# A change to a kernel

A Trainium2 kernel in raw Bass. Each change is traced through the code before it is run; then its result is given, and at the end why.

## The inputs

From the reference program:

~~~python
kernel_name = 'mk_adaln_d2_jaxref_r8_9cf02e'
~~~

The reference program's inputs, by name, type and shape:

~~~text
L0_attn_x: float32 [8, 256, 128]
L0_attn_wq: float32 [128, 8, 128]
L0_attn_wk: float32 [128, 8, 128]
L0_attn_wv: float32 [128, 8, 128]
L0_attn_wo: float32 [8, 128, 128]
L0_ffn_q_nw: float32 [255, 128]
L0_ffn_q_nb: float32 [255]
L0_ffn_q_w1: float32 [256, 128, 16]
L0_ffn_q_b1: float32 [256, 16]
L0_ffn_q_w2: float32 [256, 16, 128]
L0_ffn_q_b2: float32 [256, 128]
L0_ffn_k_nw: float32 [255, 128]
L0_ffn_k_nb: float32 [255]
L0_ffn_k_w1: float32 [256, 128, 16]
L0_ffn_k_b1: float32 [256, 16]
L0_ffn_k_w2: float32 [256, 16, 128]
L0_ffn_k_b2: float32 [256, 128]
L0_ffn_v_nw: float32 [255, 128]
L0_ffn_v_nb: float32 [255]
L0_ffn_v_w1: float32 [256, 128, 16]
L0_ffn_v_b1: float32 [256, 16]
L0_ffn_v_w2: float32 [256, 16, 128]
L0_ffn_v_b2: float32 [256, 128]
L0_ffn_f_nw: float32 [255, 128]
L0_ffn_f_nb: float32 [255]
L0_ffn_f_w1: float32 [256, 128, 16]
L0_ffn_f_b1: float32 [256, 16]
L0_ffn_f_w2: float32 [256, 16, 128]
L0_ffn_f_b2: float32 [256, 128]
L0_c: float32 [8, 128]
L0_wmod: float32 [128, 768]
L1_attn_W_in: float32 [128, 512]
L1_attn_conv_w: float32 [256, 4]
L1_attn_conv_b: float32 [256]
L1_attn_W_x: float32 [256, 96]
L1_attn_W_dt: float32 [64, 256]
L1_attn_b_dt: float32 [256]
L1_attn_A_log: float32 [256, 16]
L1_attn_D: float32 [256]
L1_attn_W_out: float32 [256, 128]
L1_ffn_Wqkv: float32 [6, 128, 3072]
L1_ffn_q_scale: float32 [6, 64]
L1_ffn_k_scale: float32 [6, 64]
L1_ffn_Wo: float32 [6, 1024, 128]
L1_ffn_ln_g: float32 [6, 128]
L1_ffn_ln_b: float32 [6, 128]
L1_ffn_W1: float32 [6, 128, 682]
L1_ffn_b1: float32 [6, 682]
L1_ffn_W2: float32 [6, 341, 128]
L1_ffn_b2: float32 [6, 128]
L1_c: float32 [8, 128]
L1_wmod: float32 [128, 768]
~~~

## The kernel

This version passes the check below. Parts that the changes do not touch are left out, as marked.

~~~python
import math
import numpy as np
import concourse.bass as bass
from concourse import mybir
from contextlib import ExitStack
F32 = mybir.dt.float32
BF16 = mybir.dt.bfloat16
ALU = mybir.AluOpType
ACT = mybir.ActivationFunctionType
AX = mybir.AxisListType
NB, T, D = 8, 256, 128
NT = T // 128
H0 = 8
NLEAF, LW, DEPTH = 256, 16, 8
NCH = NLEAF * LW // 128
DI, NS, DTR, KC = 256, 16, 64, 4
# ... lines 17 to 20 left out
BIG = 1e30
LN_EPS = 1e-5
class Count:
    def __init__(self, sem, per, credit=0):
        self.sem, self.per, self.credit = sem, per, credit
    def at(self, it, k, lag=0):
        return it * self.per + (k + self.credit - lag)
# ... lines 28 to 30 left out
        self.filled = [ctx.enter_context(nc.semaphore(f"filled{b}")) for b in range(8)]
        self.drained = [ctx.enter_context(nc.semaphore(f"drained{b}")) for b in range(8)]
# ... lines 33 to 35 left out
        self.banks, self.iterations, self.at = banks, iterations, {}
# ... lines 37 to 42 left out
    def out(self, name):
        return self.banks.ps[:, self.at[name][0], :]
    def free(self, it, name):
        b, _, before = self.at[name]
        return self.banks.drained[b], it * self.nd[b] + (self.banks.base_drained[b] + before + 1)
    def filled(self, it, name):
        b, n, _ = self.at[name]
        return self.banks.filled[b], it * self.nf[b] + (self.banks.base_filled[b] + n)
    def sem_filled(self, name):
        return self.banks.filled[self.at[name][0]]
    def sem_drained(self, name):
        return self.banks.drained[self.at[name][0]]
# ... lines 55 to 58 left out
class Core:
    def __init__(self, nc, ctx, dram):
        self.nc, self.ctx, self.dram = nc, ctx, dram
        self.banks = Banks(nc, ctx)
        self.xT = self.sb(ctx, "xT", [128, NB * T])
        self.mod = [self.sb(ctx, f"mod{i}", [128, 6, NB]) for i in range(2)]
        self.mean_w = self.sb(ctx, "mean_w", [128, 128])
        self.ident = self.sb(ctx, "ident", [128, 128])
# ... lines 67 to 69 left out
    def sb(self, ctx, name, shape, dt=F32):
        return ctx.enter_context(self.nc.sbuf_tensor(name, shape, dt))
    def sem(self, name):
        return self.ctx.enter_context(self.nc.semaphore(name))
EPS_LN, EPS_RMS, EPS_TINY, EPS_HALFLOG, EPS_ONE = range(5)
EPS_VALUES = (LN_EPS, 1e-6, 1e-5, 0.5 * math.log(2.0 ** 16), 1.0)
class Norm:
    def __init__(self, core, jobs, name, cent, sq, rs, centered, squared, scaled):
        self.c, self.jobs, self.name = core, jobs, name
        self.cent, self.sq, self.rs = cent, sq, rs
        self.centered, self.squared, self.scaled = centered, squared, scaled
    def pe_mean(self, pe, it, src):
        pe.wait_ge(*self.jobs.free(it, self.name + "mean"))
        self.c.nc.tensor.matmul(self.jobs.out(self.name + "mean")[:, 0:T], self.c.mean_w[:, :], src,
                                               start=True, stop=True).then_inc(self.jobs.sem_filled(self.name + "mean"), 1)
    def pe_var(self, pe, it, k):
        pe.wait_ge(self.squared.sem, self.squared.at(it, k))
        self.pe_var_ready(pe, it)
    def pe_var_ready(self, pe, it):
        pe.wait_ge(*self.jobs.free(it, self.name + "var"))
        self.c.nc.tensor.matmul(self.jobs.out(self.name + "var")[:, 0:T], self.c.mean_w[:, :],
                                               self.sq[:, :], start=True, stop=True).then_inc(self.jobs.sem_filled(self.name + "var"), 1)
    def dve_center(self, dve, it, src):
        dve.wait_ge(*self.jobs.filled(it, self.name + "mean"))
        self.c.nc.vector.tensor_tensor(self.cent[:, :], src,
                                                         self.jobs.out(self.name + "mean")[:, 0:T],
                                                         ALU.subtract).then_inc(self.jobs.sem_drained(self.name + "mean"), 1)
        dve.drain()
        dve.sem_inc(self.centered.sem, 1)
    def act_square(self, act, it, k=1):
        act.wait_ge(self.centered.sem, self.centered.at(it, k))
        self.c.nc.scalar.activation(self.sq[:, :], self.cent[:, :], ACT.Square).then_inc(self.squared.sem, 1)
    def act_root(self, act, it, k, sample=False):
        self.act_square(act, it, k)
        self.act_rsqrt(act, it, sample)
    def act_rsqrt(self, act, it, sample=False):
# ... lines 106 to 118 left out
        last = nc.scalar.activation(self.rs[:, :], self.rs[:, :], ACT.Exp, scale=-0.5)
        last.then_inc(self.jobs.sem_drained(self.name + "var"), 1)
        act.drain()
        act.sem_inc(self.scaled.sem, 1)
def cols(b):
    return bass.ds(b * T, T)
def spread(ap, n, at=1):
# ... lines 126 to 128 left out
def prepare(core):
    nc, d = core.nc, core.dram
    with ExitStack() as ctx:
        sb = lambda *a: core.sb(ctx, *a)
# ... lines 133 to 136 left out
        loads, ready, silu, have_one = (core.sem(n) for n in ("prep_loads", "prep_consts", "prep_silu", "prep_mod"))
        jobs = Jobs(core.banks, [("mod0", 0, 1), ("mod1", 1, 1)], 1)
        with nc.Block() as block:
            @block.sync
            def _(sp):
                for i in range(2):
                    sp.dma_start(c[:, i, :], d[f"c{i}"]).then_inc(loads, 16)
# ... lines 144 to 149 stand in the diff
                for b in range(8):
                    pool.sem_inc(core.banks.drained[b], 1)
                pool.sem_inc(core.one, 1)
                nc.gpsimd.memset(core.mean_w[:, :], 1.0 / D)
# ... lines 154 to 158 left out
            def _(act):
                act.wait_ge(loads, 96)
                nc.scalar.activation(s[:, :, :], c[:, :, :], ACT.Silu).then_inc(silu, 1)
            @block.tensor
            def _(pe):
                pe.wait_ge(silu, 1)
                for i in range(2):
                    pe.wait_ge(*jobs.free(0, f"mod{i}"))
# ... lines 167 to 169 left out
                    last.then_inc(jobs.sem_filled(f"mod{i}"), 1)
            @block.vector
            def _(dve):
                for i in range(2):
                    m = core.mod[i]
                    dve.wait_ge(*jobs.filled(0, f"mod{i}"))
                    nc.vector.tensor_copy(m[:, :, :].rearrange("p a b -> p (a b)"),
                                                       jobs.out(f"mod{i}")[:, 0:6 * NB]).then_inc(jobs.sem_drained(f"mod{i}"), 1)
# ... lines 178 to 191 left out
def attention0(core):
    nc, d = core.nc, core.dram
    with ExitStack() as ctx:
        sb = lambda *a: core.sb(ctx, *a)
# ... lines 196 to 200 left out
        cent, lsq, lrs = sb("cent0", [128, T]), sb("lsq0", [128, T]), sb("lrs0", [128, T])
        V = sb("V0", [128, NT, H0 * D])
        sq, a, bq, c, rq, qk = (sb(n + "0", [128, 2, 2 * T]) for n in ("sq", "a", "bq", "cq", "rq", "qkn"))
        P = sb("P0", [128, 2, 384])
        rd = sb("rd0", [128, 2, T])
        oT = sb("oT0", [128, H0, T])
        loads = core.sem("l0a_loads")
        S = lambda n, per, credit=0: Count(core.sem("l0a_" + n), per, credit)
        centered, squared, scaled, h_ready = S("centered", 1), S("squared", 1), S("scaled", 1), S("h_ready", 1)
        V_ready, sq_ready, ab_ready, c_ready = S("V_ready", 4), S("sq_ready", H0), S("ab_ready", H0), S("c_ready", H0)
        rq_ready, qkn_ready = S("rq_ready", H0), S("qkn_ready", H0, 2)
        P_ready, P_masked = S("P_ready", H0, 2), S("P_masked", H0)
        rd_ready, o_ready = S("rd_ready", H0), S("o_ready", H0, 2)
        plan = [("mean", 6, 1), ("var", 7, 1)] + [(f"V{j}", j % 4, 1) for j in range(4)]
# ... lines 215 to 224 left out
        jobs = Jobs(core.banks, plan, NB)
        norm = Norm(core, jobs, "", cent, lsq, lrs, centered, squared, scaled)
        x = core.xT
        with nc.Block() as block:
# ... lines 229 to 356 left out
            def _(dve):
# ... lines 358 to 360 left out
                with dve.Fori(0, NB) as b:
# ... lines 362 to 398 left out
                    nc.vector.scalar_tensor_tensor(x[:, cols(b)], jobs.out("WO")[:, 0:T],
                                                                core.mod[0][:, 2, bass.ds(b, 1)], x[:, cols(b)],
                                                                ALU.mult, ALU.add).then_inc(jobs.sem_drained("WO"), 1)
# ... lines 402 to 404 left out
class Routed:
    def __init__(self, core, ctx, nets):
        sb = lambda *a: core.sb(ctx, *a)
# ... lines 408 to 413 left out
        self.b2 = [sb(f"b2_{n}", [128, 2 * D]) for n in nets]
        self.loads = core.sem(f"loads_{nets}")
        self.total = 16 * 6 * len(nets)
    def load(self, core, sp):
        for i, n in enumerate(self.nets):
            for part in ("nw", "nb", "w1", "b1", "w2", "b2"):
                dst = {"nw": self.nw, "nb": self.nb, "w1": self.w1, "b1": self.b1, "w2": self.w2, "b2": self.b2}[part][i]
                sp.dma_start(dst[:, :], core.dram[f"{n}_{part}"]).then_inc(self.loads, 16)
def routed0(core):
    nc, R = core.nc, core.routed
    G = 3 * NT
    NP = NCH // 2
    net_of = lambda i: R if i < 3 else F
# ... lines 427 to 468 stand in the diff
                F.load(core, sp)
            @block.tensor
            def _(pe):
                pe.wait_ge(R.loads, R.total)
                pe.wait_ge(consts.sem, 1)
                pe.sem_inc(hid_used.sem, hid_used.credit)
                def route(b, i, src):
                    pe.wait_ge(*jobs.free(b, f"R{i}"))
                    for t in range(NT):
                        o = jobs.out(f"R{i}")[:, t * NLEAF:(t + 1) * NLEAF]
# ... lines 479 to 495 stand in the diff
                        if p < NP:
                            n = f"H{i}.{p}"
                            pe.wait_ge(*jobs.free(b, n))
                            for c in (2 * p, 2 * p + 1):
# ... lines 500 to 578 stand in the diff
                                                        jobs.out(n)[:, (c % 2) * T:(c % 2 + 1) * T], func,
                                                        bias=net_of(i).b1[i % 3][:, c:c + 1])
# ... lines 581 to 621 stand in the diff
                nc.gpsimd.memset(rows1[:, :], 1.0)
                pool.drain()
                nc.gpsimd.affine_select(out=expand[:, :], in_=expand[:, :], compare_op=ALU.is_ge, fill=0.0, base=0,
# ... lines 625 to 627 left out
                                        pattern=[[-1, 16 * 128]], channel_multiplier=LW)
                pool.drain()
                pool.sem_inc(consts.sem, 1)
# ... lines 631 to 642 stand in the diff
                    nc.vector.tensor_copy(two(pa, 1)[:, :, :, 1], bits[:, 0:g, 0:1])
                    nc.vector.tensor_scalar(two(pa, 1)[:, :, :, 0], bits[:, 0:g, 0:1], -1.0, 1.0, ALU.mult, ALU.add)
                    dve.drain()
                    for lv in range(1, DEPTH):
                        n = 2 ** lv
                        src, dst = path[(lv + 1) % 2][:, 0:g, 0:n], two(path[lv % 2], n)
                        nc.vector.tensor_tensor(dst[:, :, :, 1], src, bits[:, 0:g, n - 1:2 * n - 1], ALU.mult)
# ... lines 650 to 665 stand in the diff
                                                           jobs.out(n)[:, (c % 2) * T:(c % 2 + 1) * T],
                                                           net_of(i).b1[i % 3][:, c:c + 1], 0.0, ALU.add, ALU.max)
# ... lines 668 to 717 stand in the diff
    NG = NS // 2
    with ExitStack() as ctx:
        sb = lambda *a: core.sb(ctx, *a)
        win, wx, wdt, wout = sb("win", [128, 2 * DI]), sb("wx", [128, 2, 96]), sb("wdt", [64, DI]), sb("wout", [128, 2, D])
        cw, cb, bdt = sb("convw", [128, 2, KC]), sb("convb", [128, 2]), sb("bdt", [128, 2])
        A, Dp = sb("A", [128, 2, NS]), sb("Dp", [128, 2])
        sel = sb("sel", [96, 2 * NS * 128])
        h = sb("h2", [128, T])
        cent, lsq, lrs = sb("cent2", [128, T]), sb("lsq2", [128, T]), sb("lrs2", [128, T])
# ... lines 727 to 730 left out
        loads = core.sem("l1a_loads")
        S = lambda n, per, credit=0: Count(core.sem("l1a_" + n), per, credit)
        centered, squared, scaled, h_ready = S("centered", 1), S("squared", 1), S("scaled", 1), S("h_ready", 1)
# ... lines 734 to 738 left out
        plan = [("mean", 6, 1), ("var", 7, 1), ("X0", 6, 1), ("X1", 7, 1), ("XD", 6, 1), ("DT", 7, 1), ("Y0", 0, 1), ("Y1", 1, 1)]
# ... lines 740 to 742 left out
        jobs = Jobs(core.banks, plan, NB)
        norm = Norm(core, jobs, "", cent, lsq, lrs, centered, squared, scaled)
        x = core.xT
        flat = lambda ap: ap.rearrange("p a b -> p (a b)")
        with nc.Block() as block:
            @block.sync
            def _(sp):
# ... lines 750 to 755 left out
            def _(pool):
# ... lines 757 to 761 left out
            def _(pe):
# ... lines 763 to 928 left out
def local1(core):
    nc, d = core.nc, core.dram
    N = L1 * NB
    FC = len(FCH)
    with ExitStack() as ctx:
        sb = lambda *a: core.sb(ctx, *a)
# ... lines 935 to 945 left out
        cent, lsq, lrs = sb("cent3", [128, T]), sb("lsq3", [128, T]), sb("lrs3", [128, T])
# ... lines 947 to 949 left out
        V = sb("V3", [128, NT, H1 * E1])
# ... lines 951 to 956 left out
        mx, sm = sb("mx3", [128, NT, H1]), sb("sm3", [128, NT, H1])
        oT = sb("oT3", [128, H1 // 2, T])
        gl, hid = sb("gl3", [128, FC, T]), sb("hid3", [128, FC, T])
        loads, consts = core.sem("l1f_loads"), core.sem("l1f_consts")
        S = lambda n, per, credit=0: Count(core.sem("l1f_" + n), per, credit)
# ... lines 962 to 1003 left out
        FRONT, MID, LATE = range(3)
        w_loaded = core.sem("l1f_weights")
        front_ok, values_ok, mid_ok, late_ok = (core.sem(f"l1f_{n}_weights") for n in ("front", "values", "mid", "late"))
        pe_steps = core.sem("l1f_pe_steps")
        qk_used, wv_used, wo_used, w1_used, w2_used = (core.sem(f"l1f_{n}_used") for n in ("wqk", "wv", "wo", "w1", "w2"))
        xs_ready, xv_ready, xs2_ready, V_ready = S("xs", 1), S("xv", 1), S("xs2", 1), S("V", NT)
        sq_ready, ab_ready, c_ready, ss_ready, rn_ready = S("sq", 2 * NT), S("ab", 2 * NT), S("c", 2 * NT, 2), S("ss", 2 * NT), S("rn", 2 * NT)
        qn_ready, t_ready = S("qn", 2 * NT, 2), S("turned", 2 * NT, 2 * NT)
        z_ready, e_ready, rs_ready, p_ready, band_ready = (S(n, NT) for n in ("z", "exps", "sums", "p", "band"))
        o_ready, pc_ready, band2_ready = S("o", NT), S("pc", NT), S("band2", NT, 1)
        centered, squared, scaled, xn_ready = S("centered", 1), S("squared", 1), S("scaled", 1), S("xn", 1)
# ... lines 1015 to 1018 left out
        order = (two(MID, "S0", 5, 4) + [(LATE, "mean", 6)] + Z(0, (0, 1, 2, 7)) + [(LATE, "var", 6)] + Tn(MID, 1, (3, 5, 4, 6))
                 + two(MID, "S1", 3, 5) + two(MID, "V0", 4, 6) + two(MID, "V1", 0, 1)
                 + [(LATE, "F0", 2), (LATE, "F1", 7), (LATE, "F2", 4)] + Z(1, (0, 1, 6, 3)) + Tn(FRONT, 0, (5, 2, 7, 4))
                 + two(MID, "O0", 5, 2) + [(LATE, "OUT2", 4)] + two(MID, "O1", 7, 0) + [(MID, "WO", 1)])
        jobs = Jobs(core.banks, [(n, b, 1) for _, n, b in order], N + 2)
        norm = Norm(core, jobs, "", cent, lsq, lrs, centered, squared, scaled)
        heads_view = lambda ap: ap.rearrange("p (h e) -> p h e", e=EH)
        def every_iteration(eng, body):
            body(0, True, False, False)
            body(1, True, True, False)
            with eng.Fori(2, N) as it:
                body(it, True, True, True)
            body(N, False, True, True)
            body(N + 1, False, False, True)
# ... lines 1033 to 1062 left out
                def skip(part, it):
                    pe.drain()
                    for _, n, b in [o for o in order if o[1] in part]:
                        pe.sem_inc(core.banks.filled[b], 1)
                        pe.sem_inc(core.banks.drained[b], 1)
# ... lines 1068 to 1072 left out
                def turn(it, t, step):
                    for y in range(2):
                        pe.wait_ge(qn_ready.sem, qn_ready.at(step, 2 * t + y + 1))
                        for j in range(2):
                            n = f"T{t}.{y}.{j}"
                            pe.wait_ge(*jobs.free(it, n))
                            for i in range(4):
                                src = qn[:, t, y, 8 * j + 2 * i:8 * j + 2 * i + 2, :, :].rearrange("p h s e -> p (h s e)")
                                last = nc.tensor.transpose(jobs.out(n)[:, i * 128:(i + 1) * 128], src, core.ident[:, :])
                            last.then_inc(jobs.sem_filled(n), 1)
# ... lines 1083 to 1318 left out
                def body(it, front, mid, late):
                    m = it - 1
                    if front:
                        rotary_sum(it, 0, 0)
                        unit(it, 0, 0)
                    if mid:
                        by_sum(m, 0)
                    if front:
                        rotary_sum(it, 0, 1)
                        unit(it, 0, 1)
                    if mid:
                        by_sum(m, 1)
                    if front:
                        rotary_sum(it, 1, 0)
                        unit(it, 1, 0)
                        rotary_sum(it, 1, 1)
                        unit(it, 1, 1)
# ... lines 1336 to 1482 left out
        core = Core(nc, ctx, dram)
# ... lines 1484 to 1543 left out
    pairs = np.arange(0, E1, 2, dtype=f)
# ... lines 1545 to 1547 left out
    scale = np.tile((((pairs + f(0.4 * E1)) / f(1.4 * E1))[None, :] ** ((t - T // 2) / f(W // 2))[:, None]).astype(f), 2)
# ... lines 1549 to 1569 left out
~~~

## The check

Each version is built for the chip and then run in the instruction-level simulator with its race detector on. The run must end, and the outputs must be finite and agree with the reference within bounds. A version can fail by a data race, a semaphore race, a deadlock, NaN or inf, wrong values, a read of memory that it has not written, or a refusal by the build. The simulator fills memory that was never written with NaN and refuses most reads of bytes that still belong to an earlier tile.

## Change 1, to the kernel above

~~~diff
--- before.py
+++ after.py
@@ -144,6 +144,7 @@
                     sp.dma_start(wmod[:, i, :], d[f"wmod{i}"]).then_inc(loads, 16)
                 sp.dma_start(core.xT[:, :], d["xT"]).then_inc(loads, 16)
                 sp.dma_start(core.ident[:, :], d["ident"]).then_inc(loads, 16)
+                core.routed.load(core, sp)
                 sp.wait_ge(loads, 96)
             @block.gpsimd
             def _(pool):
@@ -427,42 +428,47 @@
     with ExitStack() as ctx:
         sb = lambda *a: core.sb(ctx, *a)
         F = Routed(core, ctx, "f")
-        h, xn, yT = (sb(n, [128, T]) for n in ("h1", "xn1", "yT1"))
+        h, xn, yT, yf = (sb(n, [128, T]) for n in ("h1", "xn1", "yT1", "yf1"))
         cent, lsq, lrs = sb("cent1", [128, T]), sb("lsq1", [128, T]), sb("lrs1", [128, T])
         rows1 = sb("rows1", [1, 128])
         expand = sb("expand", [128, 16 * 128], BF16)
         bits, pa, pb = (sb(n, [128, G, NLEAF]) for n in ("bits", "path_a", "path_b"))
-        ohT = sb("ohT", [128, 3, 2 * T])
-        mask = sb("leafmask", [128, 3, 2 * T], BF16)
+        pb3 = sb("path_b3", [128, NT, NLEAF])
+        ohT = sb("ohT", [128, 4, 2 * T])
+        mask = sb("leafmask", [128, 4, 2 * T], BF16)
         hid = sb("hid", [128, 4, 2 * T])
         qkv = sb("qkv1", [128, 3, T])
-        V = sb("V1", [128, T])
-        P, PT = sb("P1", [128, NT, T]), sb("PT1", [128, NT, T])
+        P = sb("P1", [128, NT, T])
         mx, sm, rsm = (sb(n, [128, NT]) for n in ("mx1", "sm1", "rsm1"))
         S = lambda n, per, credit=0: Count(core.sem("l0f_" + n), per, credit)
         centered, squared, scaled = S("centered", 2), S("squared", 2), S("scaled", 2)
-        h_ready, xn_ready, oh_ready, mask_ready, oht_ready = S("h_ready", 1), S("xn_ready", 1), S("onehot", 2), S("mask", 4), S("ohT", 4)
+        h_ready, xn_ready, oh_ready, oh3_ready = (S(n, 1) for n in ("h_ready", "xn_ready", "onehot", "onehot3"))
+        mask_ready, oht_ready, mask3_ready, oht3_ready = S("mask", 3), S("ohT", 3), S("mask3", 1), S("ohT3", 1)
         hid_act, hid_dve, hid_used = S("hid_act", 4 * NP // 2), S("hid_dve", 4 * NP // 2), S("hid_used", 4 * NP, 4)
-        qkv_ready, V_ready, mx_ready, e_ready, P_ready, PT_ready, y_ready = (
-            S("qkv", 3), S("V", 1), S("max", 1), S("exps", 1), S("P", 1), S("PT", 1), S("y", 1))
+        qkv_ready, V_ready, mx_ready, e_ready, P_ready, PT_ready, y_ready, yf_ready = (
+            S("qkv", 3), S("V", 1), S("max", 1), S("exps", 1), S("P", 1), S("PT", 1), S("y", 1), S("yf", 1))
         consts = S("consts", 1)
-        plan = [("mean", 6, 1), ("var", 7, 1), ("xmean", 6, 1), ("xvar", 7, 1)]
-        plan += [(f"R{i}", 6 + i % 2, 1) for i in range(3)] + [(f"T{i}", 6 + (i + 1) % 2, 1) for i in range(3)]
-        ring = 0
-        def net_plan(i):
-            nonlocal ring
-            out = [(f"A{i}", 4 + i % 2, 1)]
+        FRONT, MID, LATE = range(3)
+        order, ring = [], 0
+        for i in range(4):
+            order.append((LATE if i == 3 else MID, f"A{i}", 4 + i % 2))
             for p in range(NP):
-                out.append((f"H{i}.{p}", ring % 4, 1))
+                order.append((LATE if i == 3 else MID, f"H{i}.{p}", ring % 4))
                 ring += 1
-            return out
-        for i in range(3):
-            plan += net_plan(i)
-        plan += [("Vt", 6, 1), ("S", 7, 1), ("PT", 6, 1), ("AV", 7, 1), ("R3", 6, 1), ("T3", 7, 1)] + net_plan(3)
-        jobs = Jobs(core.banks, plan, NB)
+        order += [(MID, "Vt", 6), (MID, "S", 7), (FRONT, "mean", 6), (FRONT, "var", 6), (FRONT, "xmean", 7), (MID, "PT", 6),
+                  (FRONT, "xvar", 7), (MID, "AV", 6), (MID, "R3", 7), (FRONT, "R0", 6), (FRONT, "R1", 7), (FRONT, "R2", 6),
+                  (MID, "T3", 7), (FRONT, "T0", 6), (FRONT, "T1", 7), (FRONT, "T2", 6)]
+        jobs = Jobs(core.banks, [(n, b, 1) for _, n, b in order], NB + 2)
         args = (cent, lsq, lrs, centered, squared, scaled)
         norm, xnorm = Norm(core, jobs, "", *args), Norm(core, jobs, "x", *args)
         x = core.xT
+        def every_iteration(eng, body):
+            body(0, True, False, False)
+            body(1, True, True, False)
+            with eng.Fori(2, NB) as it:
+                body(it, True, True, True)
+            body(NB, False, True, True)
+            body(NB + 1, False, False, True)
         with nc.Block() as block:
             @block.sync
             def _(sp):
@@ -479,17 +485,14 @@
                         nc.tensor.matmul(o, src[:, t * 128:(t + 1) * 128], net_of(i).nw[i % 3][:, :], start=True, stop=False)
                         last = nc.tensor.matmul(o, rows1[:, :], net_of(i).nb[i % 3][:, :], start=False, stop=True)
                     last.then_inc(jobs.sem_filled(f"R{i}"), 1)
-                def turn(b, i, g):
+                def turn(b, i, path, g):
                     pe.wait_ge(*jobs.free(b, f"T{i}"))
                     for lt in range(2):
                         for t in range(NT):
                             last = nc.tensor.transpose(jobs.out(f"T{i}")[:, lt * T + t * 128:lt * T + (t + 1) * 128],
-                                                       pb[:, g + t, lt * 128:(lt + 1) * 128], core.ident[:, :])
+                                                       path[:, g + t, lt * 128:(lt + 1) * 128], core.ident[:, :])
                     last.then_inc(jobs.sem_filled(f"T{i}"), 1)
-                def net(b, i, src):
-                    k = i % 3
-                    pe.wait_ge(mask_ready.sem, mask_ready.at(b, i + 1))
-                    pe.wait_ge(oht_ready.sem, oht_ready.at(b, i + 1))
+                def net(b, i, src, between):
                     acc = jobs.out(f"A{i}")[:, 0:T]
                     pe.wait_ge(*jobs.free(b, f"A{i}"))
                     for p in range(NP + 1):
@@ -500,79 +503,127 @@
                                 o = jobs.out(n)[:, (c % 2) * T:(c % 2 + 1) * T]
                                 lt = c // 16
                                 nc.tensor.matmul(o, expand[:, (c % 16) * 128:(c % 16 + 1) * 128],
-                                                 mask[:, k, lt * T:(lt + 1) * T], start=True, stop=False)
+                                                 mask[:, i, lt * T:(lt + 1) * T], start=True, stop=False)
                                 last = nc.tensor.matmul(o, net_of(i).w1[i % 3][:, c * 128:(c + 1) * 128], src[:, :],
                                                         start=False, stop=True)
                             last.then_inc(jobs.sem_filled(n), 1)
                         if p == 0:
                             for lt in range(2):
-                                nc.tensor.matmul(acc, net_of(i).b2[i % 3][:, lt * D:(lt + 1) * D], ohT[:, k, lt * T:(lt + 1) * T],
+                                nc.tensor.matmul(acc, net_of(i).b2[i % 3][:, lt * D:(lt + 1) * D], ohT[:, i, lt * T:(lt + 1) * T],
                                                  start=(lt == 0), stop=False)
                         else:
                             m = p - 1
                             made = hid_act if m % 2 == 0 else hid_dve
-                            pe.wait_ge(made.sem, made.at(b, i * (NP // 2) + m // 2 + 1))
+                            pe.wait_ge(made.sem, made.at(b - 1, i * (NP // 2) + m // 2 + 1))
                             for c in (2 * m, 2 * m + 1):
                                 last = nc.tensor.matmul(acc, net_of(i).w2[i % 3][:, c * D:(c + 1) * D],
                                                         hid[:, m % 4, (c % 2) * T:(c % 2 + 1) * T],
                                                         start=False, stop=(c == NCH - 1))
                             if m < NP - 1:
                                 last.then_inc(hid_used.sem, 1)
+                        between(p)
                     last.then_inc(jobs.sem_filled(f"A{i}"), 1)
                     pe.sem_inc(hid_used.sem, 1)
-                with pe.Fori(0, NB) as b:
-                    norm.pe_mean(pe, b, x[:, cols(b)])
-                    norm.pe_var(pe, b, 1)
-                    pe.wait_ge(h_ready.sem, h_ready.at(b, 1))
-                    xnorm.pe_mean(pe, b, h[:, :])
-                    xnorm.pe_var(pe, b, 2)
-                    pe.wait_ge(xn_ready.sem, xn_ready.at(b, 1))
-                    for i in range(3):
-                        route(b, i, xn)
-                    pe.wait_ge(oh_ready.sem, oh_ready.at(b, 1))
-                    for i in range(3):
-                        turn(b, i, i * NT)
-                    for i in range(3):
-                        net(b, i, xn)
-                    pe.wait_ge(qkv_ready.sem, qkv_ready.at(b, 3))
-                    pe.wait_ge(*jobs.free(b, "Vt"))
-                    for t in range(NT):
-                        last = nc.tensor.transpose(jobs.out("Vt")[:, t * 128:(t + 1) * 128],
-                                                   qkv[:, 2, t * 128:(t + 1) * 128], core.ident[:, :])
-                    last.then_inc(jobs.sem_filled("Vt"), 1)
-                    pe.wait_ge(*jobs.free(b, "S"))
-                    for t in range(NT):
-                        last = nc.tensor.matmul(jobs.out("S")[:, t * T:(t + 1) * T], qkv[:, 0, t * 128:(t + 1) * 128],
-                                                qkv[:, 1, :], start=True, stop=True)
-                    last.then_inc(jobs.sem_filled("S"), 1)
-                    pe.wait_ge(P_ready.sem, P_ready.at(b, 1))
-                    pe.wait_ge(*jobs.free(b, "PT"))
-                    for kt in range(NT):
+                def skip(names):
+                    pe.drain()
+                    for _, n, b in order:
+                        if n in names:
+                            pe.sem_inc(core.banks.filled[b], 1)
+                            pe.sem_inc(core.banks.drained[b], 1)
+                def small(it, front, mid, p):
+                    m = it - 1
+                    for there, at, names in ((mid, 1, ["Vt", "S"]), (front, 2, ["mean"]), (front, 3, ["var"]), (front, 6, ["xmean"]),
+                                             (mid, 7, ["PT"]), (front, 8, ["xvar"]), (mid, 9, ["AV"]), (mid, 11, ["R3"]),
+                                             (front, 12, ["R0", "R1", "R2"]), (mid, NP, ["T3"])):
+                        if p == at and not there:
+                            skip(names)
+                    if mid and p == 1:
+                        pe.wait_ge(qkv_ready.sem, qkv_ready.at(m, 3))
+                        pe.wait_ge(*jobs.free(it, "Vt"))
                         for t in range(NT):
-                            last = nc.tensor.transpose(jobs.out("PT")[:, kt * T + t * 128:kt * T + (t + 1) * 128],
-                                                       P[:, t, kt * 128:(kt + 1) * 128], core.ident[:, :])
-                    last.then_inc(jobs.sem_filled("PT"), 1)
-                    pe.wait_ge(PT_ready.sem, PT_ready.at(b, 1))
-                    pe.wait_ge(V_ready.sem, V_ready.at(b, 1))
-                    pe.wait_ge(*jobs.free(b, "AV"))
-                    for kt in range(NT):
-                        last = nc.tensor.matmul(jobs.out("AV")[:, 0:T], V[:, kt * 128:(kt + 1) * 128], PT[:, kt, :],
-                                                start=(kt == 0), stop=(kt == NT - 1))
-                    last.then_inc(jobs.sem_filled("AV"), 1)
-                    pe.wait_ge(y_ready.sem, y_ready.at(b, 1))
-                    pe.wait_ge(F.loads, F.total)
-                    route(b, 3, yT)
-                    pe.wait_ge(oh_ready.sem, oh_ready.at(b, 2))
-                    turn(b, 3, 0)
-                    net(b, 3, yT)
+                            last = nc.tensor.transpose(jobs.out("Vt")[:, t * 128:(t + 1) * 128],
+                                                       qkv[:, 2, t * 128:(t + 1) * 128], core.ident[:, :])
+                        last.then_inc(jobs.sem_filled("Vt"), 1)
+                        pe.wait_ge(*jobs.free(it, "S"))
+                        for t in range(NT):
+                            last = nc.tensor.matmul(jobs.out("S")[:, t * T:(t + 1) * T], qkv[:, 0, t * 128:(t + 1) * 128],
+                                                    qkv[:, 1, :], start=True, stop=True)
+                        last.then_inc(jobs.sem_filled("S"), 1)
+                    if front and p == 2:
+                        norm.pe_mean(pe, it, x[:, bass.ds(it * T, T)])
+                    if front and p == 3:
+                        pe.wait_ge(squared.sem, squared.at(it, 1))
+                        norm.pe_var_ready(pe, it)
+                    if front and p == 6:
+                        pe.wait_ge(h_ready.sem, h_ready.at(it, 1))
+                        xnorm.pe_mean(pe, it, h[:, :])
+                    if mid and p == 7:
+                        pe.wait_ge(P_ready.sem, P_ready.at(m, 1))
+                        pe.wait_ge(*jobs.free(it, "PT"))
+                        for kt in range(NT):
+                            for t in range(NT):
+                                last = nc.tensor.transpose(jobs.out("PT")[:, kt * T + t * 128:kt * T + (t + 1) * 128],
+                                                           P[:, t, kt * 128:(kt + 1) * 128], core.ident[:, :])
+                        last.then_inc(jobs.sem_filled("PT"), 1)
+                    if front and p == 8:
+                        pe.wait_ge(squared.sem, squared.at(it, 2))
+                        xnorm.pe_var_ready(pe, it)
+                    if mid and p == 9:
+                        pe.wait_ge(PT_ready.sem, PT_ready.at(m, 1))
+                        pe.wait_ge(V_ready.sem, V_ready.at(m, 1))
+                        pe.wait_ge(*jobs.free(it, "AV"))
+                        for kt in range(NT):
+                            last = nc.tensor.matmul(jobs.out("AV")[:, 0:T], qkv[:, 2, kt * 128:(kt + 1) * 128], P[:, kt, :],
+                                                    start=(kt == 0), stop=(kt == NT - 1))
+                        last.then_inc(jobs.sem_filled("AV"), 1)
+                    if mid and p == 11:
+                        pe.wait_ge(y_ready.sem, y_ready.at(m, 1))
+                        pe.wait_ge(F.loads, F.total)
+                        route(it, 3, yT)
+                    if front and p == 12:
+                        pe.wait_ge(xn_ready.sem, xn_ready.at(it, 1))
+                        for i in range(3):
+                            route(it, i, xn)
+                    if p == NP:
+                        if mid:
+                            pe.wait_ge(oh3_ready.sem, oh3_ready.at(m, 1))
+                            turn(it, 3, pb3, 0)
+                        if front:
+                            pe.wait_ge(oh_ready.sem, oh_ready.at(it, 1))
+                            for i in range(3):
+                                turn(it, i, pb, i * NT)
+                        else:
+                            skip(["T0", "T1", "T2"])
+                def body(it, front, mid, late):
+                    if mid:
+                        for i in range(3):
+                            pe.wait_ge(mask_ready.sem, mask_ready.at(it - 1, i + 1))
+                            pe.wait_ge(oht_ready.sem, oht_ready.at(it - 1, i + 1))
+                            net(it, i, xn, lambda p: None)
+                    else:
+                        skip([n for part, n, _ in order if part == MID and n[0] in "AH" and n != "AV"])
+                        if late:
+                            pe.sem_inc(hid_used.sem, 3 * NP)
+                    if late:
+                        pe.wait_ge(mask3_ready.sem, mask3_ready.at(it - 2, 1))
+                        pe.wait_ge(oht3_ready.sem, oht3_ready.at(it - 2, 1))
+                        pe.wait_ge(yf_ready.sem, yf_ready.at(it - 2, 1))
+                        net(it, 3, yf, lambda p: small(it, front, mid, p))
+                    else:
+                        skip([n for part, n, _ in order if part == LATE])
+                        if mid:
+                            pe.sem_inc(hid_used.sem, NP)
+                        for p in range(NP + 1):
+                            small(it, front, mid, p)
+                every_iteration(pe, body)
             @block.scalar
             def _(act):
                 act.wait_ge(R.loads, R.total)
                 act.preload_act_table_set("natural_log_exp_and_others")
-                def hidden(b, i, func, pairs):
+                def hidden(b, i, func, pairs, between=None):
                     for p in pairs:
                         n = f"H{i}.{p}"
-                        act.wait_ge(hid_used.sem, hid_used.at(b, i * NP + p + 1, 4))
+                        act.wait_ge(hid_used.sem, hid_used.at(b - 1, i * NP + p + 1, 4))
                         act.wait_ge(*jobs.filled(b, n))
                         for c in (2 * p, 2 * p + 1):
                             last = nc.scalar.activation(hid[:, p % 4, (c % 2) * T:(c % 2 + 1) * T],
@@ -581,41 +632,76 @@
                         last.then_inc(jobs.sem_drained(n), 1)
                         act.drain()
                         act.sem_inc((hid_act if p % 2 == 0 else hid_dve).sem, 1)
-                with act.Fori(0, NB) as b:
-                    norm.act_root(act, b, 1)
-                    xnorm.act_root(act, b, 2, sample=True)
-                    for i in range(3):
-                        act.wait_ge(*jobs.filled(b, f"T{i}"))
-                        nc.scalar.activation(mask[:, i, :], jobs.out(f"T{i}"), ACT.Copy, scale=BIG, bias=-BIG).then_inc(jobs.sem_drained(f"T{i}"), 1)
+                        if between is not None:
+                            between(p)
+                def small(it, front, mid, p):
+                    m = it - 1
+                    if mid and p == 1:
+                        act.wait_ge(*jobs.filled(it, "Vt"))
+                        nc.scalar.activation(qkv[:, 2, :], jobs.out("Vt")[:, 0:T], ACT.Copy).then_inc(jobs.sem_drained("Vt"), 1)
                         act.drain()
-                        act.sem_inc(mask_ready.sem, 1)
-                    for i in range(3):
-                        hidden(b, i, ACT.Relu, range(0, NP, 2))
-                        act.wait_ge(*jobs.filled(b, f"A{i}"))
-                        nc.scalar.activation(qkv[:, i, :], jobs.out(f"A{i}")[:, 0:T], ACT.Copy).then_inc(jobs.sem_drained(f"A{i}"), 1)
+                        act.sem_inc(V_ready.sem, 1)
+                    if front and p == 2:
+                        norm.act_square(act, it, 1)
+                    if p == 3:
+                        act.preload_act_table_set("natural_log_exp_and_others")
+                    if mid and p == 3:
+                        act.wait_ge(mx_ready.sem, mx_ready.at(m, 1))
+                        for t in range(NT):
+                            last = nc.scalar.activation(P[:, t, :], jobs.out("S")[:, t * T:(t + 1) * T], ACT.Exp,
+                                                        scale=1.0 / math.sqrt(D), bias=mx[:, t:t + 1], accum_out=sm[:, t:t + 1])
+                        last.then_inc(jobs.sem_drained("S"), 1)
                         act.drain()
-                        act.sem_inc(qkv_ready.sem, 1)
-                    act.wait_ge(*jobs.filled(b, "Vt"))
-                    nc.scalar.activation(V[:, :], jobs.out("Vt")[:, 0:T], ACT.Copy).then_inc(jobs.sem_drained("Vt"), 1)
-                    act.drain()
-                    act.sem_inc(V_ready.sem, 1)
-                    act.wait_ge(mx_ready.sem, mx_ready.at(b, 1))
-                    for t in range(NT):
-                        last = nc.scalar.activation(P[:, t, :], jobs.out("S")[:, t * T:(t + 1) * T], ACT.Exp,
-                                                    scale=1.0 / math.sqrt(D), bias=mx[:, t:t + 1], accum_out=sm[:, t:t + 1])
-                    last.then_inc(jobs.sem_drained("S"), 1)
-                    act.drain()
-                    act.sem_inc(e_ready.sem, 1)
-                    act.wait_ge(*jobs.filled(b, "PT"))
-                    nc.scalar.activation(PT[:, :, :].rearrange("p a b -> p (a b)"), jobs.out("PT"), ACT.Copy).then_inc(jobs.sem_drained("PT"), 1)
-                    act.drain()
-                    act.sem_inc(PT_ready.sem, 1)
-                    act.wait_ge(*jobs.filled(b, "T3"))
-                    nc.scalar.activation(mask[:, 0, :], jobs.out("T3"), ACT.Copy, scale=BIG, bias=-BIG).then_inc(jobs.sem_drained("T3"), 1)
-                    act.drain()
-                    act.sem_inc(mask_ready.sem, 1)
-                    act.wait_ge(F.loads, F.total)
-                    hidden(b, 3, ACT.Gelu, range(NP))
+                        act.sem_inc(e_ready.sem, 1)
+                    if front and p == 3:
+                        norm.act_rsqrt(act, it)
+                    if front and p == 7:
+                        xnorm.act_square(act, it, 2)
+                    if mid and p == 7:
+                        act.wait_ge(*jobs.filled(it, "PT"))
+                        nc.scalar.activation(P[:, :, :].rearrange("p a b -> p (a b)"), jobs.out("PT"), ACT.Copy)\
+                            .then_inc(jobs.sem_drained("PT"), 1)
+                        act.drain()
+                        act.sem_inc(PT_ready.sem, 1)
+                    if front and p == 8:
+                        act.preload_act_table_set("natural_log_exp_and_others")
+                        xnorm.act_rsqrt(act, it, sample=True)
+                    if p == NP - 1:
+                        if mid:
+                            act.wait_ge(*jobs.filled(it, "T3"))
+                            nc.scalar.activation(mask[:, 3, :], jobs.out("T3"), ACT.Copy, scale=BIG, bias=-BIG)\
+                                .then_inc(jobs.sem_drained("T3"), 1)
+                            act.drain()
+                            act.sem_inc(mask3_ready.sem, 1)
+                        if front:
+                            for i in range(3):
+                                act.wait_ge(*jobs.filled(it, f"T{i}"))
+                                nc.scalar.activation(mask[:, i, :], jobs.out(f"T{i}"), ACT.Copy, scale=BIG, bias=-BIG)\
+                                    .then_inc(jobs.sem_drained(f"T{i}"), 1)
+                                act.drain()
+                                act.sem_inc(mask_ready.sem, 1)
+                def body(it, front, mid, late):
+                    if mid:
+                        for i in range(3):
+                            hidden(it, i, ACT.Relu, range(0, NP, 2))
+                            act.wait_ge(*jobs.filled(it, f"A{i}"))
+                            nc.scalar.activation(qkv[:, i, :], jobs.out(f"A{i}")[:, 0:T], ACT.Copy)\
+                                .then_inc(jobs.sem_drained(f"A{i}"), 1)
+                            act.drain()
+                            act.sem_inc(qkv_ready.sem, 1)
+                    elif late:
+                        act.sem_inc(hid_act.sem, 3 * NP // 2)
+                        act.sem_inc(hid_dve.sem, 3 * NP // 2)
+                    if late:
+                        act.wait_ge(F.loads, F.total)
+                        hidden(it, 3, ACT.Gelu, range(NP), lambda p: small(it, front, mid, p))
+                    else:
+                        for p in range(NP):
+                            small(it, front, mid, p)
+                        if mid:
+                            act.sem_inc(hid_act.sem, NP // 2)
+                            act.sem_inc(hid_dve.sem, NP // 2)
+                every_iteration(act, body)
             @block.gpsimd
             def _(pool):
                 nc.gpsimd.memset(expand[:, :], 1.0)
@@ -631,12 +717,12 @@
             @block.vector
             def _(dve):
                 dve.wait_ge(R.loads, R.total)
-                def decide(b, ids, g):
+                def decide(b, ids, bits, pa, pb, g):
                     for i in ids:
                         dve.wait_ge(*jobs.filled(b, f"R{i}"))
                         k = (i % 3) * NT
                         nc.vector.tensor_scalar(bits[:, k:k + NT, :].rearrange("p a b -> p (a b)"),
-                                                             jobs.out(f"R{i}"), 0.0, None, ALU.is_gt).then_inc(jobs.sem_drained(f"R{i}"), 1)
+                                                jobs.out(f"R{i}"), 0.0, None, ALU.is_gt).then_inc(jobs.sem_drained(f"R{i}"), 1)
                     dve.drain()
                     path = [pa, pb]
                     two = lambda t, n: t[:, 0:g, 0:2 * n].rearrange("p g (n two) -> p g n two", two=2)
@@ -650,16 +736,13 @@
                         dve.drain()
                         nc.vector.tensor_tensor(dst[:, :, :, 0], src, dst[:, :, :, 1], ALU.subtract)
                         dve.drain()
-                    dve.sem_inc(oh_ready.sem, 1)
-                def onehots(b, i):
-                    dve.wait_ge(mask_ready.sem, mask_ready.at(b, i + 1))
-                    nc.vector.tensor_scalar(ohT[:, i % 3, :], mask[:, i % 3, :], 0.0, None, ALU.is_equal)
-                    dve.drain()
-                    dve.sem_inc(oht_ready.sem, 1)
+                def onehots(i):
+                    nc.vector.tensor_scalar(ohT[:, i, :], mask[:, i, :], 0.0, None, ALU.is_equal)
+                    dve.drain()
                 def hidden(b, i):
                     for p in range(1, NP, 2):
                         n = f"H{i}.{p}"
-                        dve.wait_ge(hid_used.sem, hid_used.at(b, i * NP + p + 1, 4))
+                        dve.wait_ge(hid_used.sem, hid_used.at(b - 1, i * NP + p + 1, 4))
                         dve.wait_ge(*jobs.filled(b, n))
                         for c in (2 * p, 2 * p + 1):
                             last = nc.vector.tensor_scalar(hid[:, p % 4, (c % 2) * T:(c % 2 + 1) * T],
@@ -668,50 +751,76 @@
                         last.then_inc(jobs.sem_drained(n), 1)
                         dve.drain()
                         dve.sem_inc(hid_dve.sem, 1)
-                with dve.Fori(0, NB) as b:
-                    norm.dve_center(dve, b, x[:, cols(b)])
-                    dve.wait_ge(scaled.sem, scaled.at(b, 1))
-                    nc.vector.tensor_tensor(cent[:, :], cent[:, :], lrs[:, :], ALU.mult)
-                    dve.drain()
-                    nc.vector.tensor_scalar(h[:, :], cent[:, :], core.mod[0][:, 4, bass.ds(b, 1)],
-                                            core.mod[0][:, 3, bass.ds(b, 1)], ALU.mult, ALU.add)
-                    dve.drain()
-                    dve.sem_inc(h_ready.sem, 1)
-                    xnorm.dve_center(dve, b, h[:, :])
-                    dve.wait_ge(scaled.sem, scaled.at(b, 2))
-                    nc.vector.tensor_tensor(xn[:, :], cent[:, :], lrs[:, :], ALU.mult)
-                    dve.drain()
-                    dve.sem_inc(xn_ready.sem, 1)
-                    decide(b, range(3), G)
-                    for i in range(3):
-                        onehots(b, i)
-                    for i in range(3):
-                        hidden(b, i)
-                    dve.wait_ge(*jobs.filled(b, "S"))
-                    nc.vector.tensor_reduce(mx[:, :], jobs.out("S").rearrange("p (a b) -> p a b", a=NT), axis=AX.X, op=ALU.max)
-                    dve.drain()
-                    nc.vector.tensor_scalar(mx[:, :], mx[:, :], -1.0 / math.sqrt(D), None, ALU.mult)
-                    dve.drain()
-                    dve.sem_inc(mx_ready.sem, 1)
-                    dve.wait_ge(e_ready.sem, e_ready.at(b, 1))
-                    nc.vector.reciprocal(rsm[:, :], sm[:, :])
-                    dve.drain()
-                    for t in range(NT):
-                        nc.vector.tensor_scalar(P[:, t, :], P[:, t, :], rsm[:, t:t + 1], None, ALU.mult)
-                    dve.drain()
-                    dve.sem_inc(P_ready.sem, 1)
-                    dve.wait_ge(*jobs.filled(b, "AV"))
-                    nc.vector.tensor_tensor(yT[:, :], jobs.out("AV")[:, 0:T], xn[:, :], ALU.add).then_inc(jobs.sem_drained("AV"), 1)
-                    dve.drain()
-                    dve.sem_inc(y_ready.sem, 1)
-                    decide(b, (3,), NT)
-                    onehots(b, 3)
-                    dve.wait_ge(*jobs.filled(b, "A3"))
-                    nc.vector.tensor_tensor(cent[:, :], jobs.out("A3")[:, 0:T], yT[:, :], ALU.add).then_inc(jobs.sem_drained("A3"), 1)
-                    dve.drain()
-                    nc.vector.scalar_tensor_tensor(x[:, cols(b)], cent[:, :], core.mod[0][:, 5, bass.ds(b, 1)],
-                                                   x[:, cols(b)], ALU.mult, ALU.add)
-                    dve.drain()
+                def body(it, front, mid, late):
+                    m = it - 1
+                    if mid:
+                        for i in range(3):
+                            hidden(it, i)
+                        dve.wait_ge(*jobs.filled(it, "S"))
+                        nc.vector.tensor_reduce(mx[:, :], jobs.out("S").rearrange("p (a b) -> p a b", a=NT), axis=AX.X, op=ALU.max)
+                        dve.drain()
+                        nc.vector.tensor_scalar(mx[:, :], mx[:, :], -1.0 / math.sqrt(D), None, ALU.mult)
+                        dve.drain()
+                        dve.sem_inc(mx_ready.sem, 1)
+                    if front:
+                        xb = x[:, bass.ds(it * T, T)]
+                        norm.dve_center(dve, it, xb)
+                    if mid:
+                        dve.wait_ge(e_ready.sem, e_ready.at(m, 1))
+                        nc.vector.reciprocal(rsm[:, :], sm[:, :])
+                        dve.drain()
+                        for t in range(NT):
+                            nc.vector.tensor_scalar(P[:, t, :], P[:, t, :], rsm[:, t:t + 1], None, ALU.mult)
+                        dve.drain()
+                        dve.sem_inc(P_ready.sem, 1)
+                    if front:
+                        dve.wait_ge(scaled.sem, scaled.at(it, 1))
+                        nc.vector.tensor_tensor(cent[:, :], cent[:, :], lrs[:, :], ALU.mult)
+                        dve.drain()
+                        nc.vector.tensor_scalar(h[:, :], cent[:, :], core.mod[0][:, 4, bass.ds(it, 1)],
+                                                core.mod[0][:, 3, bass.ds(it, 1)], ALU.mult, ALU.add)
+                        dve.drain()
+                        dve.sem_inc(h_ready.sem, 1)
+                        xnorm.dve_center(dve, it, h[:, :])
+                    if mid:
+                        dve.wait_ge(*jobs.filled(it, "AV"))
+                        nc.vector.tensor_tensor(yT[:, :], jobs.out("AV")[:, 0:T], xn[:, :], ALU.add)\
+                            .then_inc(jobs.sem_drained("AV"), 1)
+                        dve.drain()
+                        dve.sem_inc(y_ready.sem, 1)
+                    if front:
+                        dve.wait_ge(scaled.sem, scaled.at(it, 2))
+                        nc.vector.tensor_tensor(xn[:, :], cent[:, :], lrs[:, :], ALU.mult)
+                        dve.drain()
+                        dve.sem_inc(xn_ready.sem, 1)
+                    if mid:
+                        decide(it, (3,), bits, pa, pb3, NT)
+                        dve.sem_inc(oh3_ready.sem, 1)
+                    if front:
+                        decide(it, range(3), bits, pa, pb, G)
+                        dve.sem_inc(oh_ready.sem, 1)
+                    if late:
+                        b = it - 2
+                        dve.wait_ge(*jobs.filled(it, "A3"))
+                        nc.vector.tensor_tensor(lsq[:, :], jobs.out("A3")[:, 0:T], yf[:, :], ALU.add)\
+                            .then_inc(jobs.sem_drained("A3"), 1)
+                        dve.drain()
+                        xb = x[:, bass.ds(b * T, T)]
+                        nc.vector.scalar_tensor_tensor(xb, lsq[:, :], core.mod[0][:, 5, bass.ds(b, 1)], xb, ALU.mult, ALU.add)
+                        dve.drain()
+                    if front:
+                        for i in range(3):
+                            dve.wait_ge(mask_ready.sem, mask_ready.at(it, i + 1))
+                            onehots(i)
+                            dve.sem_inc(oht_ready.sem, 1)
+                    if mid:
+                        nc.vector.tensor_copy(yf[:, :], yT[:, :])
+                        dve.drain()
+                        dve.sem_inc(yf_ready.sem, 1)
+                        dve.wait_ge(mask3_ready.sem, mask3_ready.at(m, 1))
+                        onehots(3)
+                        dve.sem_inc(oht3_ready.sem, 1)
+                every_iteration(dve, body)
         jobs.close()
 def mamba1(core):
     nc, d = core.nc, core.dram
~~~

### Trace

1. The diff in order.
- `prepare`, sync: adds `core.routed.load(core, sp)` before `sp.wait_ge(loads, 96)`. It writes all of R's weight tiles and raises `R.loads`.
- `routed0`, tiles: adds `yf` and `pb3`, widens `ohT` and `mask` to 4, drops `V` and `PT`.
- Semaphores: splits `oh3`, `mask3`, `oht3`, adds `yf`.
- Plan: reordered into FRONT/MID/LATE, `NB + 2` iterations.
- PE, ACT, DVE: bodies pipelined; net 3 trails by one iteration, with `small` woven in.

2. Jobs per bank. Bank 6 in the plan: Vt, mean, var, PT, AV, R0, R2, T0, T2. PE's `small` fires p=1 Vt, 2 mean, 3 var, 7 PT, 9 AV, 12 R0/R2, 16 T0/T2: equal. Bank 7: S, xmean, xvar, R3, R1, T3, T1 against p=1, 6, 8, 11, 12, 16, 16: equal. Banks 0-3 follow `ring`; A uses 4 and 5.

3. Can `skip` let a bank be reused early? It raises `drained` by 1 without waiting, e.g. at it=0 p=7 (PT) while ACT may still read var. The next real wait, R0's `free`, demands every earlier drain of bank 6, var included, so one missing drain holds it. `pe.drain()` precedes the increments, so earlier fills are counted first.

4. `hid_used`: 64 per batch plus 4 credit; NP=16. At it=1, three nets give 48 and `pe.sem_inc(hid_used.sem, NP)` gives 16, total 68. ACT at it=2 first waits `at(1, 1, 4)` = 65. Through it=8 the total is 516. At it=9 PE adds 48, giving 564; net 3 waits 561 first. These agree.

5. `hid_act`/`hid_dve`: 32 per batch. it=1 yields 24 each from the nets, then ACT adds 8. Does ACT's add to `hid_dve` mix with DVE's? ACT reaches it after `Vt` is filled, which PE does after its nets consumed every DVE increment. Later, net 3's ACT increments follow H3 fills, again after those nets. At it=9 ACT adds 24 and needs 8*32+25; these agree.

6. Deadlock in a middle trip (it=2). PE p=1 needs `qkv_ready`, posted before ACT's `hidden(it, 3, ...)`. ACT p=2 waits `centered`, which needs PE's mean at p=2. PE p=3 needs that square; ACT p=3 needs `mx` and then var. PE p=6 needs `h_ready`, reached after DVE's `P` scaling. PE p=7 PT, ACT p=7, PE p=8 xvar, ACT p=8, PE p=9 AV, p=11 R3, p=12 R0-R2 follow. R1 on bank 7 needs R3 drained by `decide(it, (3,), ...)`, after DVE's `xn`. T1 needs T3 drained, which ACT does at p=15. PE's p=16 matmuls need only hidden 15, posted before that. No cycle appears.

7. Buffer reuse.
- `xn`: rewritten after `scaled(it, 2)`, past PE's nets; DVE's own `yT` read comes earlier with a drain.
- `yf` and `ohT[3]`: rewritten after A3 is filled, so net 3 has finished reading.
- `mask[3]`: rewritten after T3, emitted at p=16, past the last H3.
- `lsq` as a temporary: written after A3, past PE's xvar.
- `P` as PT: copied after the transposes fill; AV waits `PT_ready`. `qkv[:, 2]` as V is written after Vt and read after `V_ready`.
- `pb3`: DVE waits `mask3_ready` before the next `decide`.

8. Space, in bytes, assuming the omitted Routed shapes: R+F about 4*35968 = 143872; routed0 57880; core about 9620. The sum is near 211372 against about 208 KiB usable. It fits on that estimate; omitted shapes keep it from being exact. The extra over the old version is 3072.

9. Now the added load. R's tiles need a load in the earlier passing version too, because PE executes `pe.wait_ge(R.loads, R.total)`, with `R.total` = 16*6*3 = 288. Where was it? The old `prepare` sync body is printed whole and has none; `routed0` sync issues `F.load(core, sp)`. So it lies in omitted lines between or outside these, most plausibly attention0's sync. The diff removes no such line: the hunks run from 144 (offset +1) directly to 427 (offset still +1). The earlier call therefore survives.

10. With both, 18 transfers are issued twice into the same tiles, and `R.loads` climbs toward 576 while readers still wait for 288. Is the first batch finished before the second begins? `sp.wait_ge(loads, 96)` covers the six prep transfers only, on another semaphore. No printed wait on `R.loads` stands between them. The Trainium skill's DMA page states that two DMAs through the same engine and queue are not ordered in their writes, and that the completion semaphore is the available order. So two writes of `w1`, `w2` and the rest are unordered.

11. Does the reader's wait close it? A wait for 288 may be met by a mix of both batches, so PE's reads of `net_of(i).w1` may also overlap a second write. That is a semaphore ambiguity as well, but it is met later, in routed0. The values are identical, so wrong numbers are not expected. Whether `core.routed` exists when `prepare` runs is in omitted lines.

12. Weighing. The pipeline itself closes in every place tried. The strongest fault is the repeated load: overlapping DMA writes with no order come first, ahead of the ambiguous 288. The uncertainty is that the surviving first load is inferred rather than printed. Forecast: a data race reported on R's weight tiles.

Verdict before the run: it fails with a data race (chance of passing: 36 in 100).

### Result

The version failed with a data race.

~~~text
RaceCondition: Single-core race (core 0)
WRITE(nw_q) without proper synchronization with prior op WRITE(nw_q) that updates loads_qkv to 16, but this WRITE only waited on loads_qkv >= 0. Both are SDMA packets (numbered per (queue, engine) ring, over the whole run, in the order their producers registered them): prior is packets on HWDGE queue of SP (qSPDynamicHW) engines 0,1,2,3,4,5,6,7,8,9,10,11,12,13,14,15 (#6 on engine 0); current is packets on HWDGE queue of SP (qSPDynamicHW) engines 0,1,2,3,4,5,6,7,8,9,10,11,12,13,14,15 (#34 on engine 0): same ring (engine 0), but no packet from #6 up to (not including) #34 carries DMB or WB, and  [cut]
Prior Instruction I-58 :  SP DMACopy out=[dt.float32@nw_q_set:[[256, 128], [1, 256]]] in=[dt.float32@in_q_nw_set:[[256, 128], [1, 256]]] queue=qSPDynamicHW mode=Copy oob_is_err=True cce_op=AluOpType.bypass single_packet=False ant_dge_precooked=True  update:S[loads_qkv]+=16
Current Instruction I-190 :  SP DMACopy out=[dt.float32@nw_q_set:[[256, 128], [1, 256]]] in=[dt.float32@in_q_nw_set:[[256, 128], [1, 256]]] queue=qSPDynamicHW mode=Copy oob_is_err=True cce_op=AluOpType.bypass single_packet=False ant_dge_precooked=True  update:S[loads_qkv]+=16
~~~

## Trying a fix

Steps 9 and 10 found it: the message's prior WRITE(nw_q), I-58, is likely the call added in `prepare`, and I-190 the surviving unprinted one. The current write waited only on `loads_qkv` >= 0. The tail is cut. The repair is to leave one load; the added line duplicates it.

~~~diff
--- before.py
+++ after.py
@@ -145,5 +145,4 @@
                 sp.dma_start(core.xT[:, :], d["xT"]).then_inc(loads, 16)
                 sp.dma_start(core.ident[:, :], d["ident"]).then_inc(loads, 16)
-                core.routed.load(core, sp)
                 sp.wait_ge(loads, 96)
             @block.gpsimd
~~~

With a single load of 18 transfers, `R.loads` ends at exactly `R.total` = 288 and each weight tile has one writer. No buffer or count of the pipeline changes. The risk is a second fault in the pipelined bodies of `routed0`, which the run never reached; steps 3 to 7 found their counts and reuse closed. An unprinted load that differs from the expected one is a smaller risk. Chance of passing: 88 in 100.

The patched version passed the check.

The run confirms that the added call was one side of the race and that the pipelined bodies pass; the patched version was not run on a chip. The patch cures the fault, adding no order. It gives up one part of the change: starting R's load in `prepare`. Deleting the surviving call instead would likely mend it too, but its place is in left-out lines, so the try could only infer it.

## Why change 1 failed

The deciding rule, in the message and on the Trainium skill's DMA page alike, is that sharing a ring does not order two DMA writes; a wait on the first one's completion does. Before the change each weight tile had one write, and a full `R.total` meant that everything had landed.

Chip harm is unclear: both copies carry the same bytes, so the rewrite itself should leave the right weights. A mixed count is a hazard that page describes for transfers sharing a semaphore.

The trace in hindsight. The forecast before the first run was right. Steps 9 and 10 decided it. Two details are false. Step 3's example does not occur: PE's p=6 wait on `h_ready` already follows ACT's drain of var, so the PT skip at p=7 comes after it; the R3 skip at p=11 beside xvar on bank 7 is such a case, and the same `free` argument covers it. In step 5 the need for 8*32+25 at it=9 is PE's wait, not ACT's. Step 9's place for the surviving call, attention0, was a guess; the message confirms a second copy but does not say where its call stands. Step 8 assumed Routed shapes; the build and the pass of the patched version settle that space suffices. Step 11's doubt whether `core.routed` exists in `prepare` is settled, since the version was built with the call there. Its second fault, the ambiguous 288, was not reported, and the patched version lacks it, as it loads once. That version keeps the whole pipeline, so the closings of steps 2 to 7 held in the simulator, apart from those two details.

To carry over. When a change adds a DMA load earlier in a kernel, look for the removal of the load it replaces; if both remain with nothing between them that proves the first load complete, two unordered writes reach the same tiles and, where both raise one semaphore, the readers' semaphore total no longer proves one complete batch.
